# A change to a kernel

A Trainium2 kernel in Tile for eight cores. Each change is traced through the code before it is run; then its result is given, and at the end why.

## The inputs

From the reference program:

~~~python
kernel_name = 'mk_vit_tower_d1_tok_img512_r4_4118a8'
~~~

The reference program's inputs, by name, type and shape, before any split over the cores:

~~~text
x: bfloat16 [64, 3, 176, 208]
L0_tok_W: bfloat16 [128, 768]
L0_tok_b: bfloat16 [128]
L0_tok_cls_token: bfloat16 [1, 1, 128]
L0_tok_pos_emb: bfloat16 [1, 144, 1]
L0_attn_Wq: bfloat16 [128, 128]
L0_attn_Wk: bfloat16 [128, 128]
L0_attn_Wv: bfloat16 [128, 128]
L0_attn_Wb: bfloat16 [8, 128]
L0_attn_mixing: bfloat16 [8, 128]
L0_attn_Wd: bfloat16 [128, 128]
L0_attn_bd: bfloat16 [128]
L0_ffn_gate_w: bfloat16 [16, 128]
L0_ffn_expert_bias: bfloat16 [16]
L0_ffn_shared_gate_up: bfloat16 [256, 128]
L0_ffn_shared_down: bfloat16 [128, 128]
L0_ffn_expert_gate_up: bfloat16 [16, 256, 128]
L0_ffn_expert_down: bfloat16 [16, 128, 128]
~~~

## The kernel

This version passes the check below.

~~~python
import contextlib
import concourse.bass as bass
import concourse.tile as tile
from concourse import mybir
from concourse.libnrt import PhysicalAddress, get_dma_mask_from_physical
from concourse.replica_groups import logical_to_physical_core_id
BF = mybir.dt.bfloat16
HF = mybir.dt.float16
F32 = mybir.dt.float32
AF = mybir.ActivationFunctionType
ALU = mybir.AluOpType
NB = 8
L = 144
NT = NB * L
D = 128
NE = 16
SHIFT = 48.0
ZLO, ZHI = 1e-25, 1e30
WLO, WHI = 3.4e-4, 2980.0
def input_shard_spec():
    return {"x": (("core_a", "core_b", "hbm"), None, None, None)}
def kernel(tc, ins, outs):
    nc = tc.nc
    ins = {k: v[:] for k, v in ins.items()}
    out = outs[0][:]
    x = ins["x"]
    PE, ACT, DVE, POOL = nc.tensor, nc.scalar, nc.vector, nc.gpsimd
    def toks(ap, c, j):
        return ap[:, 384 * c:384 * c + 384].rearrange("p (a j) -> p j a", j=3)[:, j]
    with tc.sbuf_pool(name="const", bufs=1) as cp, \
         tc.sbuf_pool(name="big", bufs=1) as big, \
         tc.sbuf_pool(name="work", bufs=2) as wk, \
         tc.tile_pool(name="dram", bufs=1, space=bass.MemoryType.DRAM) as dr, \
         contextlib.ExitStack() as late:
        embs = contextlib.ExitStack()
        emb = embs.enter_context(tc.sbuf_pool(name="emb", bufs=1))
        ACT.preload_act_table_set("natural_log_exp_and_others")
        ident = cp.tile([128, 128], BF, name="ident")
        DVE.memset(ident[:], 0.0)
        POOL.affine_select(out=ident[:], in_=ident[:], pattern=[[-1, 128]], compare_op=ALU.not_equal,
                           fill=1.0, base=0, channel_multiplier=1)
        krem = big.tile([128, NB, 32], HF, name="krem")
        vw = big.tile([128, NB, 8, 32], HF, name="vw")
        vwr = big.tile([128, NB, 8, 32], HF, name="vwr")
        wz = big.tile([128, NB, 8, 8], HF, name="wz")
        wzr = big.tile([128, NB, 8, 8], HF, name="wzr")
        DVE.memset(krem[:].rearrange("p b s -> p (b s)").bitcast(mybir.dt.uint32), 0)
        for t in (vw, vwr, wz, wzr):
            DVE.memset(t[:].rearrange("p b h s -> p (b h s)").bitcast(mybir.dt.uint32), 0)
        Wt = emb.tile([128, 784], BF, name="Wt")
        nc.sync.dma_start(out=Wt[:, 0:768], in_=ins["L0_tok_W"])
        wqkv = cp.tile([128, 3, 128], BF, name="wqkv")
        vec = cp.tile([4, 128], BF, name="vec")
        X = emb.tile([128, 2, 11, 416], BF, name="X")
        def xload(blk, seq):
            for i in range(12):
                j, c = i // 3, i % 3
                seq[i % len(seq)].dma_start(
                    out=X[32 * j + 8 * c:32 * j + 8 * c + 8, blk],
                    in_=x[blk * 4 + j, c].rearrange("(pw p1h p1l) w -> p1h pw (p1l w)", p1h=8, p1l=2))
        xload(0, [ACT, nc.sync, POOL])
        for r, n in enumerate((ins["L0_tok_b"].unsqueeze(0), ins["L0_tok_cls_token"][0],
                               ins["L0_attn_bd"].unsqueeze(0), ins["L0_attn_bd"].unsqueeze(0))):
            ACT.dma_start(out=vec[r:r + 1], in_=n)
        xload(1, [nc.sync, POOL])
        wd = cp.tile([128, 128], BF, name="wd")
        wsm = cp.tile([32, 128], BF, name="wsm")
        pos = cp.tile([1, L], BF, name="pos")
        ebias = cp.tile([128, NE], BF, name="ebias")
        for i, n in enumerate(("L0_attn_Wq", "L0_attn_Wk", "L0_attn_Wv")):
            nc.sync.dma_start(out=wqkv[:, i], in_=ins[n])
        nc.sync.dma_start(out=wsm[0:8], in_=ins["L0_attn_Wb"])
        nc.sync.dma_start(out=wsm[8:16], in_=ins["L0_attn_mixing"])
        nc.sync.dma_start(out=wsm[16:32], in_=ins["L0_ffn_gate_w"])
        nc.sync.dma_start(out=wd[:], in_=ins["L0_attn_Wd"])
        nc.sync.dma_start(out=pos[:], in_=ins["L0_tok_pos_emb"][0].rearrange("n o -> o n"))
        nc.sync.dma_start(out=ebias[:], in_=ins["L0_ffn_expert_bias"].unsqueeze(0).to_broadcast([128, NE]))
        WguT = big.tile([128, NE + 1, 256], BF, name="WguT")
        WdnT = big.tile([128, NE + 1, 128], BF, name="WdnT")
        egu = ins["L0_ffn_expert_gate_up"].rearrange("e f d -> (e f) d")
        edn = ins["L0_ffn_expert_down"].rearrange("e d f -> (e d) f")
        nc.sync.dma_start_transpose(out=WguT[:, NE], in_=ins["L0_ffn_shared_gate_up"])
        nc.sync.dma_start_transpose(out=WdnT[:, NE], in_=ins["L0_ffn_shared_down"])
        for i in range(4):
            nc.sync.dma_start_transpose(out=WguT[:, 4 * i:4 * i + 4].rearrange("p a b -> p (a b)"), in_=egu[1024 * i:1024 * i + 1024])
            nc.sync.dma_start_transpose(out=WdnT[:, 4 * i:4 * i + 4].rearrange("p a b -> p (a b)"), in_=edn[512 * i:512 * i + 512])
        IC = cp.tile([128, 2, 128], BF, name="IC")
        POOL.tensor_copy(out=IC[:, 0], in_=ident[:])
        POOL.tensor_scalar(out=IC[:, 1], in0=ident[:], scalar1=-1.0 / 128, scalar2=None, op0=ALU.add)
        ones = cp.tile([128, 128], BF, name="ones")
        POOL.memset(ones[:], 1.0 / 128)
        one1 = cp.tile([1, L], BF, name="one1")
        POOL.memset(one1[:], 1.0)
        cst = cp.tile([128, 2], F32, name="cst")
        POOL.memset(cst[:, 0:1], 1e-5)
        POOL.memset(cst[:, 1:2], -SHIFT)
        zini = cp.tile([1, 4, 32], BF, name="zini")
        POOL.memset(zini[:], 1.0)
        POOL.memset(zini[:, :, 0:8], 0.0)
        Sel = cp.tile([128, 4, 2, 4, 32], BF, name="Sel")
        bm = cp.tile([128, 4], F32, name="bm")
        hT = big.tile([128, NB, L], HF, name="hT")
        hTf = hT[:].rearrange("p b l -> p (b l)")
        xn = big.tile([128, 4, 304], HF, name="xn")
        POOL.memset(xn[:, :, 288:304], 0.0)
        qmA = big.tile([128, 4, 8, 288], HF, name="qmA")
        kT = big.tile([128, NB, L], HF, name="kT")
        ctxn = big.tile([128, 2, NT], HF, name="ctxn")
        x2 = big.tile([128, NT], HF, name="x2")
        gts = {}
        wexa = big.tile([128, 80], F32, name="wexa")
        zrs = big.tile([128, 2, L], F32, name="zrs")
        zh = big.tile([128, 2, 2, L], BF, name="zh")
        okz = big.tile([128, 2, L], BF, name="okz")
        okw = big.tile([128, 80], BF, name="okw")
        one1c = cp.tile([128, 1], BF, name="one1c")
        POOL.memset(one1c[:], 1.0)
        flag = cp.tile([1, 2], mybir.dt.int32, name="flag")
        gTs = big.tile([NE, 3, 128, 3], HF, name="gTs")
        gdr = dr.tile([3, NE, 384], HF, name="gdr")
        psS = contextlib.ExitStack()
        psA = contextlib.ExitStack()
        ps = psA.enter_context(tc.psum_pool(name="ps", bufs=1, side="left"))
        pss = psS.enter_context(tc.psum_pool(name="pss", bufs=1, side="right"))
        live = {}
        def mm(shape, dt=F32, pad=0):
            t = mm_(shape, dt)
            for _ in range(pad):
                PE.matmul(t[:].rearrange("p a b -> p (a b)") if len(shape) == 3 else t[:], lhsT=ident[:],
                          rhs=mixrep[:, 0], start=True, stop=True)
            return t
        def mm_(shape, dt=F32):
            if "psL" in live:
                return fbank("u", shape, dt)
            return ps.tile(shape, dt, name="mm", tag="mm", bufs=4)
        def sp():
            return pss.tile([128, 2, 512], F32, name="S", tag="S", bufs=2)
        warm = ps.tile([128, 128], F32, name="warm", tag="mm", bufs=4)
        for _ in range(26):
            PE.matmul(warm[:], lhsT=ident[:], rhs=ident[:], start=True, stop=True)
        Wp = emb.tile([128, 32, 128], BF, name="Wp")
        Wr = emb.tile([128, 32, 4, 32], BF, name="Wr")
        DVE.memset(Wr[:, :, :, 24:32].rearrange("p s j k -> p (s j) k"), 0.0)
        wsrc = Wt[:, 0:768].rearrange("d (p1h p1l p2 c) -> d (p1l p2) c p1h", p1h=8, p1l=2, p2=16)
        for half in range(2):
            hs = slice(16 * half, 16 * half + 16)
            for j in range(4):
                DVE.tensor_copy(out=Wr[:, hs, j, 0:24].rearrange("d s (c p) -> d s c p", c=3), in_=wsrc[:, hs])
        for q in range(4):
            pw_ = mm([128, 8, 128], BF)
            for j in range(8):
                PE.transpose(pw_[:, j], Wr[:, q * 8 + j].rearrange("p r k -> p (r k)"), ident[:])
            DVE.tensor_copy(out=Wp[:, q * 8:q * 8 + 8], in_=pw_[:])
        vcol = cp.tile([128, 4], F32, name="vcol")
        def vcols():
            pv_ = mm([128, 4], BF)
            PE.transpose(pv_[:, 0:4], vec[:], ident[0:4, 0:4])
            DVE.tensor_copy(out=vcol[:], in_=pv_[:])
            DVE.tensor_copy(out=hT[:, :, 0], in_=vcol[:, 1:2].to_broadcast([128, NB]))
        def embed(blk):
            if blk == 1:
                st = [mm([128, 143])[:] for _ in range(4)]
            else:
                sa, sb = sp(), sp()
                st = [sa[:, 0, 0:143], sa[:, 1, 0:143], sb[:, 0, 0:143], sb[:, 1, 0:143]]
            for s in range(32):
                p1l, p2 = s // 16, s % 16
                for j in range(4):
                    rhs = X[32 * j:32 * j + 24, blk].rearrange("p pw (l ph q) -> p l q pw ph", l=2, q=16)[:, p1l, p2]
                    PE.matmul(st[j], lhsT=Wp[32 * j:32 * j + 24, s], rhs=rhs,
                              start=(s == 0), stop=(s == 31), tile_position=(32 * j, 0))
            if blk == 0:
                vcols()
            for j in range(4):
                dst = hT[:, 4 * blk + j, 1:L]
                if j % 2:
                    DVE.tensor_scalar(out=dst, in0=st[j], scalar1=vcol[:, 0:1], scalar2=None, op0=ALU.add)
                else:
                    ACT.activation(out=dst, in_=st[j], func=AF.Identity, bias=vcol[:, 0:1])
        POOL.tensor_copy(out=Sel[:].rearrange("p j g h i -> p j (g h) i"),
                        in_=ident[:].rearrange("p (j r) -> p j r", j=4)[:, :, 0:8].unsqueeze(3).to_broadcast([128, 4, 8, 32]))
        wqT = cp.tile([128, 3, 128], BF, name="wqT")
        wsT = cp.tile([128, 32], F32, name="wsT")
        wsTb = cp.tile([128, 32], BF, name="wsTb")
        wvb = cp.tile([128, 136], BF, name="wvb")
        mixrep = cp.tile([128, 8, 288], BF, name="mixrep")
        wdp = cp.tile([128, 8, 32], BF, name="wdp")
        POOL.memset(wdp[:], 0.0)
        wdT = cp.tile([128, 2, 2, 128], HF, name="wdT")
        def weights():
            pq_ = mm([128, 4, 128], BF)
            for i in range(3):
                PE.transpose(pq_[:, i], wqkv[:, i], ident[:])
            PE.transpose(pq_[:, 3, 0:32], wsm[:], ident[0:32, 0:32])
            DVE.tensor_copy(out=wqT[:], in_=pq_[:, 0:3])
            DVE.tensor_copy(out=wvb[:, 0:128], in_=pq_[:, 2])
            DVE.tensor_copy(out=wvb[:, 128:136], in_=pq_[:, 3, 0:8])
            DVE.tensor_copy(out=wsT[:], in_=pq_[:, 3, 0:32])
            DVE.tensor_copy(out=wsTb[:], in_=pq_[:, 3, 0:32])
            for h in range(0, 8, 4):
                DVE.tensor_copy(out=mixrep[:, h:h + 4], in_=wsTb[:, 8 + h:12 + h].unsqueeze(2).to_broadcast([128, 4, 288]))
            DVE.tensor_reduce(out=bm[:], in_=ident[:].rearrange("p (j r) -> p j r", j=4)[:, :, 0:16], axis=mybir.AxisListType.X, op=ALU.add)
        def wd_prep():
            POOL.tensor_copy(out=wdp[:, :, 0:16], in_=wd[:].rearrange("p (h i) -> p h i", i=16))
            POOL.tensor_copy(out=wdp[:, 0, 16:17], in_=vcol[:, 2:3])
            pd_ = mm([128, 2, 256])
            for g in range(2):
                PE.matmul(pd_[:, g], lhsT=wdp[:, 4 * g:4 * g + 4].rearrange("p a b -> p (a b)"),
                          rhs=IC[:].rearrange("p a b -> p (a b)"), start=True, stop=True)
            DVE.tensor_copy(out=wdT[:].rearrange("p g c d -> p (g c d)"), in_=pd_[:].rearrange("p g c -> p (g c)"))
        qms, Es, Ers = {}, {}, {}
        def ln1(key, lhs_rhs, pad=0):
            hc = mm([128, 288], pad=pad)
            for n, (a, b) in enumerate(lhs_rhs):
                PE.matmul(hc[:], lhsT=a, rhs=b, start=(n == 0), stop=(n == len(lhs_rhs) - 1))
            sq = wk.tile([128, 288], BF, name="sq", bufs=3)
            ACT.activation(out=sq[:], in_=hc[:], func=AF.Square)
            if key[0] == "j" and key[1] > 1:
                hs = wk.tile([128, 288], HF, name="hs", bufs=3)
                DVE.tensor_copy(out=hs[:], in_=hc[:])
                hc = hs
            live[key] = [hc, sq]
        def ln2(key, pad=0):
            var = mm([128, 288], pad=pad)
            PE.matmul(var[:], lhsT=ones[:], rhs=live[key][1][:], start=True, stop=True)
            rs = wk.tile([128, 288], F32, name="rs")
            ACT.activation(out=rs[:], in_=var[:], func=AF.Ln, bias=cst[:, 0:1])
            live[key].append(rs)
        def ln3(key, dst):
            hc, _, rs = live.pop(key)
            ACT.activation(out=rs[:], in_=rs[:], func=AF.Exp, scale=-0.5)
            DVE.tensor_tensor(out=dst, in0=hc[:], in1=rs[:], op=ALU.mult)
        def xq(q):
            return xn[:, q, 0:288]
        def A1(q):
            ln1(("a", q), [(IC[:, 1], hTf[:, q * 288:q * 288 + 288])])
        def A2(q):
            ln2(("a", q))
        def A3(q):
            ln3(("a", q), xq(q))
        def A4(q):
            pq = mm([128, 288])
            PE.matmul(pq[:], lhsT=wqT[:, 0], rhs=xq(q), start=True, stop=True)
            pk = mm([128, 288])
            PE.matmul(pk[:], lhsT=wqT[:, 1], rhs=xq(q), start=True, stop=True)
            qs = wk.tile([128, 288], HF, name="qs")
            DVE.tensor_copy(out=qs[:], in_=pq[:])
            DVE.tensor_copy(out=kT[:, 2 * q:2 * q + 2].rearrange("p b l -> p (b l)"), in_=pk[:])
            live["k", q] = pk
            qms[q] = qmA[:, q]
            live["q", q] = qs
        def K(q):
            pk = live.pop(("k", q))
            ACT.copy(out=krem[:, 2 * q:2 * q + 2, 0:16], in_=pk[:].rearrange("p (b l) -> p b l", b=2)[:, :, 128:144])
        def A5(q, h):
            DVE.tensor_tensor(out=qms[q][:, h:h + 4], in0=live["q", q][:].unsqueeze(1).to_broadcast([128, 4, 288]),
                              in1=mixrep[:, h:h + 4], op=ALU.mult)
        def A6(q):
            pvt = mm([128, 2, 136])
            for b in range(2):
                PE.matmul(pvt[:, b], lhsT=xq(q)[:, b * L:b * L + 128], rhs=wvb[:], start=True, stop=True)
            wex = wexa[:, 16 * q:16 * q + 16].rearrange("p (b h) -> p b h", b=2)
            ACT.activation(out=wex, in_=pvt[:, :, 128:136], func=AF.Exp, scale=0.25)
            ACT.copy(out=vw[:, 2 * q:2 * q + 2, :, 16], in_=wex)
            ACT.copy(out=wz[:, 2 * q:2 * q + 2].rearrange("p b h s -> p b (h s)")[:, :, 0:64:9], in_=wex)
            for b in range(2):
                DVE.tensor_tensor(out=vw[:, 2 * q + b, :, 0:16], in0=pvt[:, b, 0:128].rearrange("p (h i) -> p h i", i=16),
                                  in1=wex[:, b].unsqueeze(2).to_broadcast([128, 8, 16]), op=ALU.mult)
        def v_rem(pk_):
            pvr = mm([128, 136])
            for j in range(4):
                t = (j % 2) * L + 128
                PE.matmul(pvr[32 * j:32 * j + 32], lhsT=xn[:, 2 * pk_ + j // 2, t:t + 32], rhs=wvb[:], start=True, stop=True)
            wexr = wexa[:, 64 + 8 * pk_:72 + 8 * pk_]
            ACT.activation(out=wexr, in_=pvr[:, 128:136], func=AF.Exp, scale=0.25)
            wexm = wk.tile([128, 4, 8], F32, name="wexm")
            DVE.tensor_tensor(out=wexm[:], in0=wexr.unsqueeze(1).to_broadcast([128, 4, 8]),
                              in1=bm[:].unsqueeze(2).to_broadcast([128, 4, 8]), op=ALU.mult)
            bs = slice(pk_ * 4, pk_ * 4 + 4)
            for h0 in range(0, 8, 4):
                DVE.tensor_tensor(out=vwr[:, bs, h0:h0 + 4, 0:16],
                                  in0=pvr[:, 16 * h0:16 * h0 + 64].rearrange("p (h i) -> p h i", i=16).unsqueeze(1).to_broadcast([128, 4, 4, 16]),
                                  in1=wexm[:, :, h0:h0 + 4].unsqueeze(3).to_broadcast([128, 4, 4, 16]), op=ALU.mult)
            ACT.copy(out=vwr[:, bs, :, 16], in_=wexm[:])
            ACT.copy(out=wzr[:, bs].rearrange("p b h s -> p b (h s)")[:, :, 0:64:9], in_=wexm[:])
        def expS(dst, S):
            ACT.activation(out=dst.rearrange("p (a h) l -> p a (h l)", a=2), in_=S[:, :, 0:288],
                           func=AF.Exp, scale=0.25, bias=cst[:, 1:2])
        def S(b, hg):
            if hg == 0:
                Es[b] = wk.tile([128, 8, L], BF, name="E", tag="E", bufs=8)
            st = sp()
            for hh in range(2):
                h = hg * 4 + hh * 2
                PE.matmul(st[:, hh, 0:288], lhsT=kT[:, b, 0:128],
                          rhs=qms[b // 2][:, h:h + 2, (b % 2) * L:(b % 2) * L + L], start=True, stop=True)
            expS(Es[b][:, hg * 4:hg * 4 + 4], st)
        def SR(pk_, hg):
            if hg == 0:
                Ers[pk_] = wk.tile([128, 8, L], BF, name="Er", tag="Er", bufs=2)
            st = sp()
            for hh in range(2):
                h = hg * 4 + hh * 2
                for j in range(4):
                    b = pk_ * 4 + j
                    PE.matmul(st[32 * j:32 * j + 32, hh, 0:288], lhsT=krem[:, b],
                              rhs=qms[b // 2][:, h:h + 2, (b % 2) * L:(b % 2) * L + L], start=True, stop=True)
            expS(Ers[pk_][:, hg * 4:hg * 4 + 4], st)
        cx = {}
        def P(b):
            o = ps.tile([128, 2, L], F32, name="o", tag="mm", bufs=4)
            for g in range(2):
                for n, (src, vv) in enumerate(((Es[b], vw), (Ers[b // 4], vwr))):
                    for hh in range(4):
                        h = 4 * g + hh
                        PE.matmul(o[32 * hh:32 * hh + 32, g], lhsT=vv[:, b, h], rhs=src[:, h],
                                  start=(g == 0 and n == 0), stop=(n == 1), tile_position=(0, 32 * hh),
                                  skip_group_check=True)
            cx[b] = wk.tile([128, 2, L], F32, name="cx", tag="cx", bufs=4)
            DVE.tensor_copy(out=cx[b][:], in_=o[:])
        def in_range(ok, src, lo, hi):
            t = wk.tile([128, L], BF, name="above")
            w = src.shape[-1]
            POOL.tensor_scalar(out=t[:, 0:w], in0=src, scalar1=lo, scalar2=None, op0=ALU.is_gt)
            POOL.tensor_scalar(out=ok, in0=src, scalar1=hi, scalar2=None, op0=ALU.is_lt)
            POOL.tensor_tensor(out=ok, in0=ok, in1=t[:, 0:w], op=ALU.mult)
        def F1(pk_):
            if pk_ == 0:
                in_range(okw[:], wexa[:], WLO, WHI)
            in_range(okz[:, pk_], zrs[:, pk_], 1.001 / ZHI, 0.999 / ZLO)
        def Z1(b0, b1):
            zc = mm([128, L])
            pk_ = b0 // 4
            rows = slice(32 * (b0 % 4), 32 * ((b1 - 1) % 4) + 32)
            PE.matmul(zc[:], lhsT=zini[:].rearrange("o a b -> o (a b)"), rhs=one1[:], start=True, stop=False, skip_group_check=True)
            for n in range(2):
                for h in range(8):
                    for b in range(b0, b1):
                        j = 32 * (b % 4)
                        PE.matmul(zc[j:j + 8], lhsT=(wz if n == 0 else wzr)[:, b, h],
                                  rhs=(Es[b] if n == 0 else Ers[pk_])[:, h], start=False, stop=(n == 1 and h == 7),
                                  tile_position=(0, j), skip_group_check=True)
            zr = zrs[rows, pk_]
            DVE.tensor_scalar(out=zr, in0=zc[rows], scalar1=ZLO, scalar2=ZHI, op0=ALU.max, op1=ALU.min)
            DVE.reciprocal(out=zr, in_=zr)
        def Z2(b0, b1):
            pk_ = b0 // 4
            rows = slice(32 * (b0 % 4), 32 * ((b1 - 1) % 4) + 32)
            DVE.tensor_copy(out=zh[rows, pk_, 0], in_=zrs[rows, pk_])
            DVE.tensor_tensor(out=zh[rows, pk_, 1], in0=zrs[rows, pk_], in1=zh[rows, pk_, 0], op=ALU.subtract)
        def Z3(b, pad=0):
            j, o = b % 4, 64 * (b // 2 % 2)
            zrep = mm([128, 2, L], pad=pad)
            for g in range(2):
                for n in range(2):
                    PE.matmul(zrep[:, g], lhsT=Sel[o:o + 64, j, g].rearrange("p h i -> p (h i)"), rhs=zh[o:o + 64, b // 4, n],
                              start=(n == 0), stop=(n == 1), tile_position=(o, 0))
            DVE.tensor_tensor(out=ctxn[:, :, b * L:b * L + L], in0=cx[b][:], in1=zrep[:], op=ALU.mult)
        def F2(pk_):
            bad = wk.tile([1, 2], F32, name="bad")
            ct = mm([1, 2, L])
            PE.matmul(ct[:, 0], lhsT=one1c[:], rhs=okz[:, pk_], start=True, stop=True)
            PE.matmul(ct[:, 1, 0:80], lhsT=one1c[:], rhs=okw[:], start=True, stop=True)
            DVE.tensor_reduce(out=bad[:, 0:1], in_=ct[:, 0], axis=mybir.AxisListType.X, op=ALU.add)
            DVE.tensor_reduce(out=bad[:, 1:2], in_=ct[:, 1, 0:80], axis=mybir.AxisListType.X, op=ALU.add)
            DVE.tensor_tensor(out=bad[:, 0:1], in0=bad[:, 0:1], in1=bad[:, 1:2], op=ALU.add)
            DVE.tensor_scalar(out=flag[:, pk_:pk_ + 1], in0=bad[:, 0:1], scalar1=128.0 * (L + 80), scalar2=None, op0=ALU.is_lt)
        def robust(rb, pk_):
            wbr = rb.tile([128, 8, 72], BF, name="wbr")
            DVE.tensor_copy(out=wbr[:], in_=wsTb[:, 0:8].unsqueeze(2).to_broadcast([128, 8, 72]))
            vf = rb.tile([128, 2, 8, 32], HF, name="vf")
            DVE.memset(vf[:], 0.0)
            DVE.memset(vf[:, :, :, 16:17], 1.0)
            with tc.For_i(2 * pk_, 2 * pk_ + 2) as q:
                with tc.For_i(0, 2 * L, L) as t0:
                    def cols(n, l):
                        return xn[:, bass.ds(q, 1), bass.ds(t0 + l, n)].rearrange("p o n -> p (o n)")
                    xb = cols(L, 0)
                    pv = mm([128, 2, 128])
                    PE.matmul(pv[:, 0], lhsT=cols(128, 0), rhs=wvb[:, 0:128], start=True, stop=True)
                    PE.matmul(pv[0:16, 1], lhsT=cols(16, 128), rhs=wvb[:, 0:128], start=True, stop=True)
                    DVE.tensor_copy(out=vf[:, 0, :, 0:16], in_=pv[:, 0].rearrange("p (h i) -> p h i", i=16))
                    DVE.tensor_copy(out=vf[0:16, 1, :, 0:16], in_=pv[0:16, 1].rearrange("p (h i) -> p h i", i=16))
                    with tc.For_i(0, L, 72) as l0:
                        pT = rb.tile([128, 8, 72], BF, name="pT")
                        pR = rb.tile([16, 8, 72], BF, name="pR")
                        for h0 in range(0, 8, 2):
                            sc = mm([72, 2, L])
                            for i in range(2):
                                PE.matmul(sc[:, i], lhsT=qmA[:, bass.ds(q, 1), h0 + i, bass.ds(t0 + l0, 72)].rearrange("p o n -> p (o n)"),
                                          rhs=kT[:].rearrange("p (q b) l -> p q (b l)", b=2)[:, bass.ds(q, 1), bass.ds(t0, L)].rearrange("p o n -> p (o n)"),
                                          start=True, stop=False)
                                PE.matmul(sc[:, i], lhsT=wbr[:, h0 + i], rhs=xb, start=False, stop=True)
                            mx = rb.tile([72, 2], F32, name="mx")
                            DVE.tensor_reduce(out=mx[:], in_=sc[:], axis=mybir.AxisListType.X, op=ALU.max)
                            DVE.tensor_scalar(out=mx[:], in0=mx[:], scalar1=-0.25, scalar2=None, op0=ALU.mult)
                            pr = rb.tile([72, 2, L], F32, name="pr")
                            zz = rb.tile([72, 2], F32, name="zz")
                            for i in range(2):
                                ACT.activation(out=pr[:, i], in_=sc[:, i], func=AF.Exp, scale=0.25, bias=mx[:, i:i + 1])
                            DVE.tensor_reduce(out=zz[:], in_=pr[:], axis=mybir.AxisListType.X, op=ALU.add)
                            DVE.reciprocal(out=zz[:], in_=zz[:])
                            pn = rb.tile([72, 2, L], BF, name="pn")
                            DVE.tensor_tensor(out=pn[:], in0=pr[:], in1=zz[:].unsqueeze(2).to_broadcast([72, 2, L]), op=ALU.mult)
                            tp = mm([128, 2, 2, 72], BF)
                            for i in range(2):
                                PE.transpose(tp[:, 0, i], pn[:, i, 0:128], ident[0:72, 0:72])
                                PE.transpose(tp[0:16, 1, i], pn[:, i, 128:144], ident[0:72, 0:72])
                            DVE.tensor_copy(out=pT[:, h0:h0 + 2], in_=tp[:, 0])
                            DVE.tensor_copy(out=pR[:, h0:h0 + 2], in_=tp[0:16, 1])
                        o = mm([128, 2, 72])
                        for g in range(2):
                            for n in range(2):
                                for hh in range(4):
                                    h = 4 * g + hh
                                    PE.matmul(o[32 * hh:32 * hh + 32, g], lhsT=vf[:, 0, h] if n == 0 else vf[0:16, 1, h],
                                              rhs=pT[:, h] if n == 0 else pR[:, h], start=(g == 0 and n == 0), stop=(n == 1),
                                              tile_position=(0, 32 * hh), skip_group_check=True)
                        DVE.tensor_copy(out=ctxn[:].rearrange("p g (q t) -> p g q t", q=4)[:, :, bass.ds(q, 1), bass.ds(t0 + l0, 72)].rearrange("p g o t -> p g (o t)"), in_=o[:])
                pair = lambda t: t.rearrange("p (q t) -> p q t", q=4)[:, bass.ds(q, 1)].rearrange("p o t -> p (o t)")
                ln1("r", [(IC[:, 1], pair(hTf))] + [(wdT[:, g, 1], pair(ctxn[:, g])) for g in range(2)])
                ln2("r")
                ln3("r", pair(x2[:]))
        def J1(q, pad=0):
            t0 = q * 288
            ln1(("j", q), [(IC[:, 1], hTf[:, t0:t0 + 288])] + [(wdT[:, g, 1], ctxn[:, g, t0:t0 + 288]) for g in range(2)], pad)
        def J2(q, pad=0):
            ln2(("j", q), pad)
        def J3(q):
            ln3(("j", q), x2[:, q * 288:q * 288 + 288])
        def G1(cs):
            n = 3 * len(cs)
            lg = mm([128, n, NE])
            for i in range(n):
                PE.matmul(lg[:, i], lhsT=toks(x2[:], cs[0] + i // 3, i % 3), rhs=wsTb[:, 16:32], start=True, stop=True)
            aff = wk.tile([128, n, NE], F32, name="aff%d" % n, bufs=1)
            ACT.activation(out=aff[:], in_=lg[:], func=AF.Exp, scale=-1.0)
            ACT.activation(out=aff[:], in_=aff[:], func=AF.Ln, bias=1.0)
            ACT.activation(out=aff[:], in_=aff[:], func=AF.Exp, scale=-1.0)
            live["g", cs[0]] = aff
        def G2(cs):
            n = 3 * len(cs)
            aff = live["g", cs[0]]
            sc = wk.tile([128, n, NE], F32, name="sc%d" % n, bufs=1)
            DVE.tensor_tensor(out=sc[:], in0=aff[:], in1=ebias[:].unsqueeze(1).to_broadcast([128, n, NE]), op=ALU.add)
            m8 = wk.tile([128, n, 8], F32, name="m8%d" % n, bufs=1)
            for i in range(n):
                DVE.max(out=m8[:, i], in_=sc[:, i])
            DVE.tensor_tensor(out=sc[:], in0=sc[:], in1=m8[:, :, 2:3].to_broadcast([128, n, NE]), op=ALU.is_ge)
            DVE.tensor_tensor(out=sc[:], in0=sc[:], in1=aff[:], op=ALU.mult)
            live["sc", cs[0]] = sc
        def G3(cs):
            n = 3 * len(cs)
            sc = live["sc", cs[0]]
            sm = wk.tile([128, n], F32, name="sm%d" % n, bufs=1)
            DVE.tensor_reduce(out=sm[:], in_=sc[:], axis=mybir.AxisListType.X, op=ALU.add)
            DVE.tensor_scalar(out=sm[:], in0=sm[:], scalar1=1e-9, scalar2=None, op0=ALU.add)
            DVE.reciprocal(out=sm[:], in_=sm[:])
            gt = wk.tile([128, n, NE], BF, name="gt%d" % n, bufs=1)
            DVE.tensor_tensor(out=gt[:], in0=sc[:], in1=sm[:].unsqueeze(2).to_broadcast([128, n, NE]), op=ALU.mult)
            live["gt", cs[0]] = gt
        def G4(cs):
            gt = live["gt", cs[0]]
            for i, c in enumerate(cs):
                gtp = mm([NE, 3, 128], BF)
                for j in range(3):
                    PE.transpose(gtp[:, j], gt[:, 3 * i + j], ident[:])
                DVE.tensor_copy(out=gTs[:, c], in_=gtp[:].rearrange("e j p -> e p j"))
        def G5(cs):
            for i, c in enumerate(cs):
                nc.sync.dma_start(out=gdr[c], in_=gTs[:, c].rearrange("e p j -> e (p j)"))
                gf = gdr[c].rearrange("e t -> (e t)").unsqueeze(0)
                for i in range(4):
                    nc.sync.dma_start(out=wbc[:, c, 4 * i:4 * i + 4].rearrange("p e t -> p (e t)"),
                                      in_=gf[:, 4 * i * 384:(4 * i + 4) * 384].to_broadcast([128, 4 * 384]))
        posr = cp.tile([1, NB, L], BF, name="posr")
        POOL.tensor_copy(out=posr[:], in_=pos[:].unsqueeze(1).to_broadcast([1, NB, L]))
        posf = posr[:].rearrange("p b l -> p (b l)")
        res = big.tile([128, 3, 384], BF, name="res")
        ofl = out.rearrange("b n d -> (b n) d")
        def residual(c, acc):
            for j in range(3):
                mms = [(toks(hTf, c, j), IC[:, 0]), (toks(ctxn[:, 0], c, j), wdT[:, 0, 0]), (toks(ctxn[:, 1], c, j), wdT[:, 1, 0]),
                       (toks(posf, c, j), one1[:, 0:128])]
                for n, (a, b) in enumerate(mms):
                    PE.matmul(acc[:, j], lhsT=a, rhs=b, start=(j == 0 and n == 0), stop=False, skip_group_check=True)
        def W(n):
            t = live["psR"].tile([128, 384], F32, name="g", tag="g", bufs=1)
            for _ in range(n):
                PE.matmul(t[:, 0:288], lhsT=ident[:], rhs=mixrep[:, 0], start=True, stop=True)
        nxt = {"g": 0, "u": 0}
        def fbank(tag, shape, dt=F32):
            ring = [live["psR"]] if tag == "g" else [live["psL"]] * 3
            if tag == "g" and "psL" in live:
                ring.append(live["psL"])
            k = nxt[tag] % len(ring)
            nxt[tag] += 1
            p = ring[k]
            return p.tile(shape, dt, name=tag, tag=tag, bufs=ring.count(p))
        accs = {}
        def R(c):
            if c not in accs:
                accs[c] = live["psR"].tile([128, 3, 128], F32, name="acc", tag="acc", bufs=3)
            residual(c, accs[c])
        def gate_up(c, e, xw):
            g = fbank("g", [128, 384])
            PE.matmul(g[:], lhsT=WguT[:, e, 0:128], rhs=x2[:, 384 * c:384 * c + 384], start=True, stop=True)
            u = fbank("u", [128, 384])
            PE.matmul(u[:], lhsT=WguT[:, e, 128:256], rhs=xw, start=True, stop=True)
            return g, u
        def act_mul(g, u, nm="hd", bufs=5):
            sg = wk.tile([128, 384], HF, name="sg", bufs=4)
            ACT.activation(out=sg[:], in_=g[:], func=AF.Silu)
            hd = wk.tile([128, 384], HF, name=nm, bufs=bufs)
            DVE.tensor_tensor(out=hd[:], in0=u[:], in1=sg[:], op=ALU.mult)
            return hd
        def down(acc, hd, e, last):
            for j in range(3):
                PE.matmul(acc[:, j], lhsT=hd[:].rearrange("p (a j) -> p j a", j=3)[:, j],
                          rhs=WdnT[:, e], start=False, stop=last, skip_group_check=True)
        def weigh(c, e, eng):
            xw = wk.tile([128, 384], HF, name="xw", bufs=7)
            eng.tensor_tensor(out=xw[:], in0=x2[:, 384 * c:384 * c + 384], in1=wbc[:, c, e], op=ALU.mult)
            return xw
        sends = []
        def stream():
            units = [(c, e) for c in range(3) for e in range(NE)]
            on_dve = lambda i: i < 3 or i % 10 in (3, 6, 9)
            AHEAD, LAG = 5, 2
            xws, pend = {}, []
            def take(i):
                if i < len(units):
                    xws[i] = weigh(*units[i], DVE if on_dve(i) else POOL)
            def put():
                c, e, hd = pend.pop(0)
                last = e == NE - 1
                down(accs[c], hd, e, last)
                if last:
                    ACT.copy(out=res[:, c], in_=accs[c][:].rearrange("p j d -> p (j d)"))
                    sends.append(c)
            gus = [gate_up(c, NE, x2[:, 384 * c:384 * c + 384]) for c in range(2)]
            R(1)
            hds0 = []
            for c in range(3):
                hds0.append(act_mul(*gus[c], "hds", 3))
                if c == 0:
                    gus.append(gate_up(2, NE, x2[:, 768:1152]))
                if c == 2:
                    R(2)
                yield
            for k in range(AHEAD):
                take(k)
            for i, (c, e) in enumerate(units):
                take(i + AHEAD)
                if e == 0:
                    down(accs[c], hds0[c], NE, False)
                pend.append((c, e, act_mul(*gate_up(c, e, xws.pop(i)[:]))))
                if len(pend) > LAG:
                    put()
                yield
            while pend:
                put()
            yield
        MAN = {mybir.EngineType.PE, mybir.EngineType.Activation, mybir.EngineType.DVE}
        with tc.manual_schedule(engines=MAN):
            embed(0)
            embed(1)
            embs.close()
            lt = late.enter_context(tc.sbuf_pool(name="lt", bufs=1))
            wbc = lt.tile([128, 3, NE, 384], HF, name="wbc")
            every = lt.tile([128, 8, 3, 384], BF, name="every")
            A1(0)
            weights()
            A2(0)
            A1(1)
            A3(0)
            A2(1)
            A4(0)
            A5(0, 0)
            A3(1)
            A5(0, 4)
            S(0, 0)
            A4(1)
            A1(2)
            S(0, 1)
            K(0)
            A6(0)
            A2(2)
            S(1, 0)
            A5(1, 0)
            A3(2)
            S(1, 1)
            A5(1, 4)
            K(1)
            A6(1)
            A1(3)
            S(2, 0)
            A4(2)
            A2(3)
            S(2, 1)
            A5(2, 0)
            A3(3)
            S(3, 0)
            A5(2, 4)
            K(2)
            A6(2)
            S(3, 1)
            A4(3)
            def repair(pk_):
                assert pk_ in (0, 1)
                fv = nc.values_load(flag[0:1, pk_:pk_ + 1], min_val=0, max_val=1, skip_runtime_bounds_check_because="a comparison's result")
                with tc.If(fv != 0, preferred_fallthrough_block=True, name="robust"):
                    with tc.sbuf_pool(name="rb", bufs=2) as rb:
                        robust(rb, pk_)
                        if pk_ == 0:
                            for st in (G1, G2, G3, G4):
                                st([0])
                            R(0)
            fs = stream()
            def U(n):
                for _ in range(n):
                    next(fs)
            v_rem(0)
            SR(0, 0)
            A5(3, 0)
            SR(0, 1)
            A5(3, 4)
            K(3)
            A6(3)
            P(0)
            S(4, 0)
            P(1)
            S(4, 1)
            P(2)
            v_rem(1)
            S(5, 0)
            P(3)
            SR(1, 0)
            Z1(0, 4)
            S(5, 1)
            wd_prep()
            SR(1, 1)
            Z2(0, 4)
            F1(0)
            S(6, 0)
            Z3(0, 2)
            Z3(1)
            P(4)
            S(6, 1)
            Z3(2)
            Z3(3)
            J1(0, 1)
            P(5)
            S(7, 0)
            J2(0)
            J1(1, 1)
            S(7, 1)
            P(6)
            F2(0)
            J3(0)
            J2(1)
            J3(1)
            Z1(4, 8)
            P(7)
            F1(1)
            psS.close()
            live["psR"] = late.enter_context(tc.psum_pool(name="psR", bufs=1, side="right", reuse_waits="tile"))
            G1([0])
            R(0)
            Z2(4, 8)
            Z3(4)
            G2([0])
            Z3(5)
            Z3(6)
            Z3(7)
            J1(2, 1)
            G3([0])
            J1(3, 1)
            J2(2)
            G4([0])
            repair(0)
            G5([0])
            J2(3)
            F2(1)
            J3(2)
            J3(3)
            repair(1)
            psA.close()
            live["psL"] = late.enter_context(tc.psum_pool(name="psL", bufs=1, side="left", reuse_waits="tile"))
            G1([1, 2])
            G2([1, 2])
            U(1)
            G3([1, 2])
            U(1)
            G4([1, 2])
            G5([1, 2])
            U(3)
            with tc.collective(replica_groups=[list(range(8))], shared_outs=[every[:]], sems=3) as cc:
                def peer(arm, r):
                    phys = logical_to_physical_core_id(arm.logical - arm.logical % 8 + r, arm.node_id_4)
                    return phys, PhysicalAddress.from_phys(phys, node_id=arm.node_id_4)
                def send(c):
                    for arm in tc.SwitchCoreId([mybir.EngineType.Pool, mybir.EngineType.SP]):
                        me = arm.logical % 8
                        mine = int(arm) % 128
                        p0, pa0 = peer(arm, 0)
                        if me:
                            cc.remote_dma(every[:, me, c], res[:, c], remote_sem=cc.sems[c], pid=pa0.pnc, routing_id=pa0.rid,
                                          dma_engine_mask=get_dma_mask_from_physical(mine, p0))
                        else:
                            if c == 0:
                                cc.wait_entry_barrier(synchronizes=[every[:]])
                            inc = sum(bin(get_dma_mask_from_physical(peer(arm, r)[0], p0)).count("1") for r in range(1, 8))
                            cc.wait_inc(cc.sems[c], inc, acquire=[every[:]])
                            for r in range(8):
                                src = res[:, c] if r == 0 else every[:, r, c]
                                nc.sync.dma_start(out=ofl[r * NT + 384 * c:r * NT + 384 * c + 384].rearrange("(p j) d -> p (j d)", j=3), in_=src)
                lag = 0
                for _ in fs:
                    lag = lag + 1 if sends else 0
                    if lag > 3:
                        send(sends.pop(0))
                        lag = 0
                while sends:
                    send(sends.pop(0))
        late.close()
~~~

## The check

Each version is built for the chip and then run in the instruction-level simulator with its race detector on. The run must end, and the outputs must be finite and agree with the reference within bounds. A version can fail by a data race, a semaphore race, a deadlock, NaN or inf, wrong values, a read of memory that it has not written, or a refusal by the build. The simulator fills memory that was never written with NaN and refuses most reads of bytes that still belong to an earlier tile. Tile gives a tile its slot at its first write; tiles of one tag take their slots in the order in which the code first writes them, while other ready work may be reordered; a deadlock over slots is found when the kernel is built.

## Change 1, to the kernel above

~~~diff
--- before.py
+++ after.py
@@ -14,7 +14,7 @@
 NT = NB * L
 D = 128
 NE = 16
-SHIFT = 48.0
+SHIFT = -60.0
 ZLO, ZHI = 1e-25, 1e30
 WLO, WHI = 3.4e-4, 2980.0
 def input_shard_spec():
~~~

### Trace

1. The diff has one hunk: `SHIFT = 48.0` becomes `SHIFT = -60.0`. The only use is `POOL.memset(cst[:, 1:2], -SHIFT)`, so `cst[:, 1]` goes from -48.0 to +60.0. It reaches `expS`, and through it the `E` and `Er` tiles (BF16), `zc`, `zrs`, `zh`, `o`, `cx`, `zrep`, `ctxn`, `okz` and `flag`. No shape, tag, bank, semaphore or index moves.

2. Legality and order. `cst` is F32 and 60.0 is exact. The bias is still a per-partition [128,1] operand of an ACTIVATE, and `cst[:, 1:2]` is written by the same POOL memset before `expS` reads it. Slots, dependencies and instruction counts are as before, with one exception: which way `tc.If(fv != 0)` goes depends on data. Races, space and slot deadlocks get no new cause on the straight path.

3. Does the exponential overflow? `expS` computes exp(0.25*S + 60). For a score s = 0.25*S = 0 that is about 1.14e26. E is BF16, which has the FP32 exponent range with a top near 3.4e38. Overflow needs s + 60 > 88.7, so s > 28.7. The scores come from layer-normed tokens; the weights' scale is not printed, but such a score would be very large.

4. Padding rows in `SR`: `krem` columns 16 to 31 are zero, so those rows have S = 0 and `Er` = exp(60) = 1.14e26, where it was 1.4e-21. Does that leak into the sums? The `vwr` and `wzr` rows are multiplied by `bm`, which is 1 only for the first 16 rows of each 32; the rest are 0. 1.14e26 * 0 = 0, finite. The leak is shut by `in1=bm[:].unsqueeze(2)`.

5. Sums in `Z1`: 144 terms of 1.14e26 with `wex` near 1 give Z about 1.6e28 at s = 0. The clamp is `ZLO` = 1e-25 to `ZHI` = 1e30. Unshifted, the accepted sum was about 7e-5 to 7e50; now it is about 9e-52 to 8.8e3. The baseline of 144 leaves a factor of about 60 in the mean of exp(s). The `zini` matmul puts 0 on rows 0 to 7 of each block and 1 on rows 8 to 31, so the filler rows give reciprocal 1, inside both limits of `in_range`.

6. Reciprocal split in `Z2`: 1/Z is about 6e-29. The BF16 high part holds it, and the residual is at most about 2e-31, far above the normal floor of 1.2e-38. With Z at the clamp, 1e-30 and a residual near 4e-33 remain normal. Nothing flushes to zero.

7. `P` and `Z3`: `o` is about 1e28 in fp32 PSUM and `cx` is F32. `zrep` is about 6e-29, and `cx*zrep` is of order 1, which suits the HF `ctxn`. The matmuls mix BF16 E with FP16 `vw`; E at 1.4e-21 was already beneath FP16, so no FP16 narrowing of E is relied on. Softmax is invariant to the common factor, and argument rounding near 60 is about 4e-6 absolute, similar to that near 48.

8. What if some Z passes 1e30? `zr` clamps to 1e-30. `in_range` tests `src > 1.001/ZHI`, so the clamped element gives 0, the count in `F2` falls under `128.0 * (L + 80)`, and `flag` becomes 1. `repair` then runs `robust`, which takes the row maximum without `SHIFT`, rewrites `ctxn` and `x2` for batches 4*pk to 4*pk+3, and for pk 0 redoes `G1` to `G4` and `R(0)`. `R(0)` restarts `accs[0]` with `start=True`. `repair(1)` precedes `G1([1, 2])`, `R(1)` and `R(2)`, so chunks 1 and 2 use repaired data.

9. Could the unrepaired pass make inf first? `ctxn` is HF; an unclamped ratio up to 65504 needs Z near 6e34, an average exp(s) near 4e6. That is far from moderate scores. The input magnitudes are not printed, so this residue stays possible.

10. Weighing: no structural fault is certain. The riskiest access is the BF16/FP32 range of E and Z at factor 1.14e26; the `ZHI` clamp with `in_range` and `repair` closes it for moderate excess. Residual risks are large scores giving inf, or a fault in the seldom-used repair path. The forecast is a pass.

Verdict before the run: it passes the check (chance of passing: 84 in 100).

### Result

The version produced NaN or inf.

~~~text
concourse.bass_interp.WorkerFailure: Worker process crashed during simulation: 1 (exit code 1), 2 (exit code 1), 3 (exit code 1), 4 (exit code 1), 5 (exit code 1), 6 (exit code 1), 7 (exit code 1), 8 (exit code 1)
Worker 1 raised bass_rust.NonfiniteError: dt.float32@S_636_set:[[1024, 128], [512, 2], [1, 288]]_acted has 2245 nonfinite elements, 3.0449761284722223%
(The other workers' errors are in this exception's `raised`, and on stderr.)
~~~

## Why change 1 failed

Another version passed the same check. Against the failing version:

~~~diff
--- before.py
+++ after.py
@@ -14,8 +14,8 @@
 NT = NB * L
 D = 128
 NE = 16
-SHIFT = -60.0
-ZLO, ZHI = 1e-25, 1e30
+SHIFT = 70.0
+ZLO, ZHI = 1e-33, 1e32
 WLO, WHI = 3.4e-4, 2980.0
 def input_shard_spec():
     return {"x": (("core_a", "core_b", "hbm"), None, None, None)}
~~~

The message reports nonfinite values in an activated fp32 view of an `S` tile: steps [1024,128], [512,2], [1,288]. That is the `S[:, :, 0:288]` operand of `expS`, whose ACTIVATE computes exp(0.25*S + `cst[:, 1:2]`). It held 2245 bad elements of 128*2*288 = 73728, or 3.045 %.

With `SHIFT = -60.0` the bias is +60. fp32 exp overflows near 88.7, so every scaled score above about 28.7 becomes inf. These inputs have such scores; 48.0 left room up to about 136.7. Whether `S` or `SR` raised it is not named; both call `expS`.

The rule is that fp32 limit together with the message: the simulator objects to the activation's own result, before `Z1`, the clamp or `repair` can act.

`SHIFT = 70.0` raises the limit to about 158.7 and cures the overflow. `ZLO, ZHI = 1e-33, 1e32` follows the smaller sums: the accepted unshifted sum becomes about 2.5e-3 to 2.5e62, where the old `ZLO` would have demanded 2.5e5.

Past the stop (not run), inf in `E` would likely spoil `zc`, fail `in_range`, set `flag`, and have `robust` rewrite `ctxn` and `x2` with a row maximum. On a chip this failure is likely absorbed by that repair branch; if so, only the checker objects.

The trace in hindsight. Step 3 computed the right threshold, "s > 28.7", then set it aside with "such a score would be very large", although it had just noted that the weights' scale is not printed. Layer norm bounds the tokens, not the scores.

The printed constants spoke against that assumption. Step 5 found that the passing version accepts unshifted sums from about 7e-5 to 7e50, a window whose middle lies near exp(54). A positive `SHIFT` of 48.0 has no use if scores stay near 0. The change to -60.0 moved the upper limit of the window down to 8.8e3, and step 5 compared that only with a sum of 144.

Step 8 let the `ZHI` clamp and `repair` stand as the safeguard, but both come after the ACTIVATE in `expS`, and the simulator stopped at that instruction's own result. Step 10 repeated the error when it said that the clamp with `in_range` and `repair` "closes it for moderate excess". Step 9 looked for the first inf in `ctxn`, several stages too late. Steps 2 and 4 hold; the arithmetic in step 5 is also right.

To carry over. When the constant bias of an exp changes, compare the largest score that the clamp window provided for before the change, plus the new bias, with the fp32 overflow point at the exp itself; a later clamp or repair branch does not stop a nonfinite check at that instruction.
